# A change to a kernel

A Trainium2 kernel in Tile for eight cores. Each change is traced through the code before it is run; then its result is given, and at the end why.

## The inputs

From the reference program:

~~~python
kernel_name = 'mk_seq_postln_d1_jaxref_r4_3f31a7'
_drawn_inputs = setup_float32
def setup_float32(seed: int=0):
    np.random.seed(seed)
    _w = jnp.asarray
    def _L0_attn_setup():
        import math
        import jax, jax.numpy as jnp
        import numpy as np
        NUM_HEADS = 32
        HIDDEN = 1024
        HEAD_DIM = HIDDEN // NUM_HEADS
        NEG_INF = -1e+30
        def _alibi_slopes(n: int) -> jnp.ndarray:
            cp2 = 2 ** math.floor(math.log2(n))
            base = 2.0 ** (-2.0 ** (-(math.log2(cp2) - 3)))
            slopes = base ** np.arange(1, cp2 + 1, dtype=np.float64)
            if cp2 != n:
                extra_base = 2.0 ** (-2.0 ** (-(math.log2(2 * cp2) - 3)))
                rem = min(cp2, n - cp2)
                extra = extra_base ** np.arange(1, 1 + 2 * rem, 2, dtype=np.float64)
                slopes = np.concatenate([slopes, extra])
            return jnp.asarray(slopes, dtype=jnp.float32)
        key = jax.random.key(0)
        k1, k2, k3 = jax.random.split(key, 3)
        B, S = (2, 512)
        hidden_states = jax.random.normal(k1, (B, S, HIDDEN), dtype=jnp.float32)
        Wqkv = jax.random.normal(k2, (HIDDEN, NUM_HEADS * HEAD_DIM + 2 * HEAD_DIM), dtype=jnp.float32) * 0.02
        Wo = jax.random.normal(k3, (HIDDEN, HIDDEN), dtype=jnp.float32) * 0.02
        return {'hidden_states': hidden_states, 'Wqkv': Wqkv, 'Wo': Wo}
    _L0_attn_in = _L0_attn_setup()
    def _L0_ffn_setup():
        import jax, jax.numpy as jnp
        import numpy as np
        GROUP_SIZE = 128
        QMAX = 7.0
        QMIN = -8.0
        def quantize_dequantize(w):
            out_f, in_f = w.shape
            wg = w.reshape(out_f, in_f // GROUP_SIZE, GROUP_SIZE)
            absmax = jnp.max(jnp.abs(wg), axis=-1, keepdims=True)
            scale = absmax / QMAX
            safe_scale = jnp.where(scale > 0, scale, 1.0)
            q = jnp.clip(jnp.round(wg / safe_scale), QMIN, QMAX)
            wq = q * scale
            return wq.reshape(out_f, in_f)
        key = jax.random.key(0)
        k1, k2, k3 = jax.random.split(key, 3)
        B, S, D_IN, D_OUT = (4, 512, 1024, 1024)
        x = jax.random.normal(k1, (B, S, D_IN), dtype=jnp.float32)
        weight = jax.random.normal(k2, (D_OUT, D_IN), dtype=jnp.float32) * 0.02
        bias = jax.random.normal(k3, (D_OUT,), dtype=jnp.float32) * 0.02
        return {'x': x, 'weight': weight, 'bias': bias}
    _L0_ffn_in = _L0_ffn_setup()
    _d = {'L0_attn_hidden_states': _L0_attn_in['hidden_states'], 'L0_attn_Wqkv': _L0_attn_in['Wqkv'], 'L0_attn_Wo': _L0_attn_in['Wo'], 'L0_ffn_weight': _L0_ffn_in['weight'], 'L0_ffn_bias': _L0_ffn_in['bias']}
    _x0 = _d['L0_attn_hidden_states']
    _d['L0_attn_hidden_states'] = jax.random.normal(jax.random.fold_in(jax.random.key(0), 1), (4, 1024, 1024), dtype=_x0.dtype)
    del _x0
    return _d
def setup_float32(seed=0):
    import zlib
    import numpy as np
    out = dict(_drawn_inputs(seed))
    spreads = {}
    factors = {'L0_ffn_bias': 3.407}
    for name, (base, spread) in spreads.items():
        noise = np.random.default_rng([zlib.crc32(name.encode()), seed]).standard_normal(out[name].shape)
        drawn = base * np.exp(spread * noise) if base else spread * noise
        out[name] = jnp.asarray(drawn.astype(out[name].dtype))
    for name, factor in factors.items():
        out[name] = (out[name] * factor).astype(out[name].dtype)
    return out
def setup_inputs():
    return {k: jnp.asarray(v).astype(jnp.bfloat16) for k, v in setup_float32(0).items()}
~~~

## The kernel

This version passes the check below.

~~~python
import math
import ml_dtypes
import numpy as np
import concourse.bass as bass
from concourse import mybir
from concourse.libnrt import PhysicalAddress, get_dma_mask_from_physical, logical_to_physical_core_id
AF = mybir.ActivationFunctionType
ALU = mybir.AluOpType
AX = mybir.AxisListType
ET = mybir.EngineType
BF = mybir.dt.bfloat16
F32 = mybir.dt.float32
I32 = mybir.dt.int32
H = 1024
NHEAD = 32
D = 32
EPS = 1e-5
MAGIC = 12582912.0
NAUG = 3
def input_shard_spec():
    return {
        "L0_attn_hidden_states": (("core_a", "core_b"), None, None),
        "L0_ffn_weight": (("core_a", "core_b", "hbm"), None),
    }
def _slopes():
    base = 2.0 ** (-(2.0 ** (-(math.log2(NHEAD) - 3))))
    return base ** np.arange(1, NHEAD + 1, dtype=np.float64)
def _split(v, n):
    out, rem = [], np.asarray(v, np.float64)
    for _ in range(n):
        p = rem.astype(np.float32).astype(ml_dtypes.bfloat16)
        out.append(p)
        rem = rem - p.astype(np.float64)
    return out
def _tables():
    bf = ml_dtypes.bfloat16
    p = np.arange(128)
    i = np.arange(64)
    par_tab = np.zeros((2, 128, 256), bf)
    for par in range(2):
        own = (p[:64, None] <= i[None, :])
        oth = (p[:64, None] <= i[None, :]) if par == 1 else (p[:64, None] < i[None, :])
        m = np.concatenate([own, oth], 0).astype(np.float32)
        par_tab[par, :, 0:128] = np.concatenate([m, m], 1).astype(bf)
        kloc = np.concatenate([2 * p[:64], 2 * p[:64] + 1 - 2 * par]).astype(np.float32)
        for r in range(4):
            par_tab[par, 32 * r, 128:256] = kloc.astype(bf)
            par_tab[par, 32 * r + 1, 128:256] = kloc.astype(bf)
            par_tab[par, 32 * r + 2:32 * r + 5, 128:256] = bf(1.0)
    s = _slopes()
    t = np.arange(512)
    am = np.zeros((4, 5, NAUG, 512), bf)
    for h in range(4 * NAUG):
        g, r = divmod(h, 4)
        c = max(0.0, 127.0 * s[h] - 60.0)
        hi, lo = _split(np.full(512, s[h]), 2)
        am[r, 0, g], am[r, 1, g] = hi, lo
        shi = hi.astype(np.float64) + lo.astype(np.float64)
        v = _split(-2.0 * shi * t - c, 3)
        for k in range(3):
            am[r, 2 + k, g] = v[k]
    sel = np.zeros((8, 128, 8), np.float32)
    for r in range(8):
        sel[r, :, r] = 1.0
    eh = np.zeros((2, 128, 8, NHEAD - 4 * NAUG), np.float32)
    for par in range(2):
        kloc = np.concatenate([2 * p[:64] + par, 2 * p[:64] + 1 - par])
        k = kloc[:, None] + 128 * np.arange(8)[None, :]
        eh[par] = np.exp(s[None, None, 4 * NAUG:] * (k[:, :, None] - 512.0))
    return eh.reshape(2, 128, -1), par_tab, am.reshape(4, 5, NAUG * 512), np.eye(128, dtype=np.float32).astype(bf), sel
def kernel(tc, ins, outs):
    nc = tc.nc
    x = ins["L0_attn_hidden_states"]
    wqkv = ins["L0_attn_Wqkv"]
    wo = ins["L0_attn_Wo"]
    wf = ins["L0_ffn_weight"]
    bf_ = ins["L0_ffn_bias"]
    out = outs[0]
    eh_np, par_np, am_np, id_np, sel_np = _tables()
    par_d = nc.inline_tensor(par_np, name="partab")
    am_d = nc.inline_tensor(am_np, name="alitab")
    eh_d = nc.inline_tensor(eh_np, name="ehtab")
    id_d = nc.inline_tensor(id_np, name="identab")
    sel_d = nc.inline_tensor(sel_np, name="seltab")
    SC = D ** -0.5
    pid = nc.sync.partition_id()
    par = pid & 1
    with (
        tc.sbuf_pool(name="wts", bufs=1) as wp,
        tc.sbuf_pool(name="work", bufs=2) as wk,
        tc.psum_pool(name="ps_s", bufs=3) as pss,
        tc.psum_pool(name="ps_g", bufs=2) as psg,
    ):
        xo = [wp.tile([128, H], BF, name=f"xo{j}") for j in range(4)]
        xv = x[0].rearrange("(c two) h -> c two h", two=2)
        wkv = wp.tile([128, 8, 64], BF, name="wkv")
        wq = wp.tile([128, 8, H], BF, name="wq")
        wos = wp.tile([128, 8, H], BF, name="wos")
        ident = wp.tile([128, 128], BF, name="ident")
        ptab = wp.tile([128, 256], BF, name="ptab")
        am = wp.tile([128, NAUG, 512], BF, name="am")
        eh = wp.tile([128, 8, NHEAD - 4 * NAUG], F32, name="eh")
        vh = wp.tile([128, 8, NHEAD - 4 * NAUG, 33], BF, name="vh")
        sel = wp.tile([128, 8], F32, name="sel")
        wsh = wk.tile([128, 8, 128], BF, name="wsh", tag="rq")
        bb = wp.tile([128, H], BF, name="bb")
        wqv = wqkv[:, :].rearrange("(t p) n -> p t n", p=128)
        nc.scalar.dma_start(out=ident[:], in_=id_d[:, :])
        for j in range(4):
            nc.sync.dma_start(out=xo[j][:], in_=xv[128 * j:128 * j + 128, bass.ds(par, 1), :])
            if j == 0:
                nc.sync.dma_start(out=wkv[:], in_=wqv[:, :, H:H + 64])
        nc.sync.dma_start(out=wq[:, :, 0:256], in_=wqv[:, :, 0:256])
        nc.sync.dma_start(out=ptab[:], in_=par_d[bass.ds(par, 1), :, :])
        for r in range(4):
            nc.sync.dma_start(out=am[32 * r:32 * r + 5, :, :], in_=am_d[r])
        nc.sync.dma_start(out=eh[:], in_=eh_d[bass.ds(par, 1), :, :])
        nc.sync.dma_start(out=sel[:], in_=sel_d[bass.ds(pid, 1), :, :])
        nc.sync.dma_start(out=wq[:, :, 256:512], in_=wqv[:, :, 256:512])
        ones = wp.tile([128, 1], BF, name="ones")
        nc.vector.memset(ones[:], 1.0)
        dum = wp.tile([128, 1], F32, name="dum")
        nc.vector.memset(dum[:], 1.0)
        nc.scalar.activation(dum[:], dum[:], AF.Exp)
        def rsqrt(y, v):
            e = nc.gpsimd
            yi, t = y.bitcast(I32), wk.tile([128, 2], F32, name="nwt", bufs=3)
            e.tensor_scalar(out=yi, in0=v.bitcast(I32), scalar1=-0.5, scalar2=float(0x5F3759DF), op0=ALU.mult, op1=ALU.add)
            for _ in range(2):
                e.tensor_scalar(out=t[:, 0:1], in0=y, scalar1=y, scalar2=v, op0=ALU.mult, op1=ALU.mult)
                e.tensor_scalar(out=t[:, 1:2], in0=t[:, 0:1], scalar1=-0.5, scalar2=1.5, op0=ALU.mult, op1=ALU.add)
                e.tensor_tensor(out=y, in0=y, in1=t[:, 1:2], op=ALU.mult)
        vv = wp.tile([128, 8, 32], BF, name="vv")
        krv = wk.tile([128, 8, 64], BF, name="krv", tag="rT")
        wall = wp.tile([128, 8, 8, 128], BF, name="wall")
        every = [wp.tile([128, 8, H], BF, name=f"every{j}") for j in range(4)]
        fin = xo
        xT = wp.tile([128, 8, 512], BF, name="xT")
        kt = wp.tile([128, 8, 128], BF, name="kt")
        va = wp.tile([128, 8, 33], BF, name="va")
        qt = [wp.tile([128, 512], BF, name=f"qt{g}") for g in range(8)]
        NP = 3
        pt = [wp.tile([128, 4, H], BF, name=f"pt{i}") for i in range(NP)]
        for i in range(NP):
            nc.gpsimd.memset(pt[i][:, :, 0:64], 0.0)
        nc.gpsimd.memset(va[:, :, 32:33], 1.0)
        with tc.collective(replica_groups=[list(range(8))], shared_outs=[krv[:], vv[:], wall[:]] + [e[:] for e in every], sems=14) as cc, tc.manual_schedule(engines={ET.PE, ET.DVE}):
            k_sem, w_sem, v_sem = cc.sems[0], cc.sems[1], cc.sems[6]
            wz = wk.tile([128, 512], BF, name="wz", tag="at")
            nc.vector.memset(wz[:], 0.0)
            wps = pss.tile([128, 512], F32, name="wps", tag="s")
            for i in range(8):
                nc.tensor.matmul(wps[:], wz[:, 0:128], wz[:], start=True, stop=True)
            wk4 = wk.tile([128, 8, 4, 32], BF, name="wk4", tag="aT")
            nc.vector.tensor_copy(wk4[:], wkv[:, :, None, 0:32].broadcast_to([128, 8, 4, 32]))
            kvp = pss.tile([128, 2, 512], F32, name="kvp", tag="s")
            vpt = pss.tile([64, 8, 32], F32, name="vpt", tag="s")
            vps = vpt[:]
            def kvproj(j):
                for t in range(8):
                    nc.tensor.matmul(kvp[:, 0, 128 * j:128 * j + 128], wk4[:, t, :, :].rearrange("p a b -> p (a b)"), xT[:, t, 128 * j:128 * j + 128], start=(j == 0 and t == 0), stop=(t == 7), skip_group_check=True)
            def vproj():
                for kb in range(8):
                    for t in range(8):
                        nc.tensor.matmul(vps[:, kb, :], xT[:, t, 64 * kb:64 * kb + 64], wkv[:, t, 32:64], start=(kb == 0 and t == 0), stop=(t == 7), skip_group_check=True)
            for j in range(4):
                tp = psg.tile([128, 8, 128], BF, name="tp", tag="gen")
                for t in range(8):
                    nc.tensor.transpose(tp[:, t, :], xo[j][:, 128 * t:128 * t + 128], ident[:])
                eng = nc.vector.tensor_copy if j % 2 == 0 else nc.scalar.copy
                eng(xT[:, :, 128 * j:128 * j + 128], tp[:])
                if j > 0:
                    kvproj(j - 1)
            kvproj(3)
            qp0 = psg.tile([128, 128], F32, name="qp0", tag="gen")
            for t in range(8):
                nc.tensor.matmul(qp0[:], wq[:, t, 0:128], xT[:, t, 384:512], start=(t == 0), stop=(t == 7))
            nc.scalar.copy(qt[0][:, 384:512], qp0[:])
            vproj()
            kto = wk.tile([128, 8, 64], BF, name="kto", tag="rT")
            nc.vector.tensor_scalar(out=kto[:], in0=kvp[:, 0, :].rearrange("p (a b) -> p a b", a=8), scalar1=SC, scalar2=None, op0=ALU.mult)
            nc.scalar.copy(vv[0:64], vps)
            nc.vector.tensor_copy(kt[:, :, 0:64], kto[:])
            for arm in tc.SwitchCoreId([ET.Pool], n=128):
                dst = PhysicalAddress.from_phys(logical_to_physical_core_id(arm.logical ^ 1))
                mask = get_dma_mask_from_physical(arm.pa.phys, dst.phys)
                n = bin(get_dma_mask_from_physical(dst.phys, arm.pa.phys)).count("1")
                cc.remote_dma(krv[:], kto[:], remote_sem=k_sem, pid=dst.pnc, routing_id=dst.rid, dma_engine_mask=mask)
                cc.remote_dma(vv[64:128], vv[0:64], remote_sem=v_sem, pid=dst.pnc, routing_id=dst.rid, dma_engine_mask=mask)
                cc.wait_inc(k_sem, n, acquire=[krv[:]])
                cc.wait_inc(v_sem, n, acquire=[vv[64:128]])
            nc.vector.tensor_copy(kt[:, :, 64:128], krv[:])
            nc.gpsimd.tensor_copy(va[:, :, 0:32], vv[:])
            nc.vector.tensor_copy(wsh[:, 0:1, 0:1], krv[:, 0:1, 0:1])
            nc.sync.dma_start(out=wsh[:], in_=wf[:, :].rearrange("p (g i) -> p g i", g=8))
            for h0 in (512, 768):
                nc.vector.tensor_copy(wq[:, 0:1, h0:h0 + 1], krv[:, 0:1, 0:1])
                nc.sync.dma_start(out=wq[:, :, h0:h0 + 256], in_=wqv[:, :, h0:h0 + 256])
            nc.vector.tensor_copy(wos[:, 0:1, 0:1], krv[:, 0:1, 0:1])
            nc.sync.dma_start(out=wos[:], in_=wo[:, :].rearrange("(t p) n -> p t n", p=128))
            nc.sync.dma_start(out=bb[:], in_=bf_[None, :].broadcast_to([128, H]))
            def qproj(g, c0, c1):
                st = {}
                def piece(t):
                    if t == 0:
                        st["qp"] = psg.tile([128, c1 - c0], F32, name="qp", tag="gen")
                    for t_ in ((t, t + 1) if c1 - c0 > 128 else (t, t + 1, t + 2, t + 3)):
                        nc.tensor.matmul(st["qp"][:], wq[:, t_, 128 * g:128 * g + 128], xT[:, t_, c0:c1], start=(t_ == 0), stop=(t_ == 7))
                    if t_ == 7:
                        nc.vector.tensor_copy(qt[g][:, c0:c1], st["qp"][:])
                if c1 - c0 > 128:
                    return [(0.4, lambda t=t: piece(t)) for t in range(0, 8, 2)]
                return [(0.27, lambda t=t: piece(t)) for t in range(0, 8, 4)]
            def vheads(g):
                h0 = 4 * (g - NAUG)
                nc.gpsimd.tensor_tensor(out=vh[:, :, h0:h0 + 4, :], in0=va[:, :, None, :].broadcast_to([128, 8, 4, 33]), in1=eh[:, :, h0:h0 + 4, None].broadcast_to([128, 8, 4, 33]), op=ALU.mult)
            def wprep():
                amx = wk.tile([128, 8], F32, name="amx", bufs=1)
                scl = wk.tile([128, 8], F32, name="scl", bufs=1)
                saf = wk.tile([128, 8], F32, name="saf", bufs=1)
                wf32 = wk.tile([128, 8, 128], F32, name="wf32", tag="u")
                ws = wk.tile([128, 1], F32, name="ws", bufs=1)
                idw = wk.tile([128, 8, 128], F32, name="idw", tag="u")
                wc = wk.tile([128, 8, 128], BF, name="wc", tag="aT")
                wT = wk.tile([128, H], BF, name="wT", tag="rT")
                def scales():
                    nc.vector.tensor_reduce(out=amx[:], in_=wsh[:], axis=AX.X, op=ALU.max, apply_absolute_value=True)
                    nc.vector.tensor_scalar(out=scl[:], in0=amx[:], scalar1=1.0 / 7.0, scalar2=None, op0=ALU.mult)
                    nc.vector.tensor_scalar(out=saf[:], in0=scl[:], scalar1=0.0, scalar2=None, op0=ALU.is_le)
                    nc.vector.tensor_tensor(out=saf[:], in0=saf[:], in1=scl[:], op=ALU.add)
                    nc.vector.reciprocal(saf[:], saf[:])
                    nc.gpsimd.tensor_tensor(out=wf32[:], in0=wsh[:], in1=saf[:, :, None].broadcast_to([128, 8, 128]), op=ALU.mult)
                def rounds():
                    nc.vector.tensor_scalar(out=wf32[:], in0=wf32[:], scalar1=MAGIC, scalar2=MAGIC, op0=ALU.add, op1=ALU.subtract)
                    nc.vector.tensor_scalar(out=wf32[:], in0=wf32[:], scalar1=7.0, scalar2=-8.0, op0=ALU.min, op1=ALU.max)
                    nc.gpsimd.tensor_tensor(out=wf32[:], in0=wf32[:], in1=scl[:, :, None].broadcast_to([128, 8, 128]), op=ALU.mult)
                    nc.gpsimd.tensor_tensor(out=idw[:], in0=ident[:, None, :].broadcast_to([128, 8, 128]), in1=sel[:, :, None].broadcast_to([128, 8, 128]), op=ALU.mult)
                def sums():
                    nc.vector.tensor_reduce(out=ws[:], in_=wf32[:], axis=AX.XY, op=ALU.add)
                    nc.vector.tensor_scalar(out=ws[:], in0=ws[:], scalar1=-1.0 / H, scalar2=-1.0 / H, op0=ALU.mult, op1=ALU.add)
                def centre():
                    nc.vector.scalar_tensor_tensor(out=wc[:], in0=wf32[:], scalar=ws[:, 0:1], in1=idw[:], op0=ALU.add, op1=ALU.add)
                def share():
                    wtp = psg.tile([128, 8, 128], BF, name="wtp", tag="gen")
                    for t in range(8):
                        nc.tensor.transpose(wtp[:, t, :], wc[:, t, :], ident[:])
                    nc.vector.tensor_copy(wT[:], wtp[:].rearrange("p a b -> p (a b)"))
                    inc = cc.remote_dma_broadcast_einops(wall[:].rearrange("p r i o -> p r (i o)"), wT[:], remote_sem=w_sem, repeat="R p f -> S p R f")
                    cc.wait_inc(w_sem, inc, acquire=[wall[:]])
                return [(-1, f) for f in (scales, rounds, sums, centre)] + [(0.53, share)]
            npt = [0]
            def attention(j, g, at):
                P = pt[npt[0] % NP]
                npt[0] += 1
                blocks = [(2 * j + 1, 64, 64)] + [(kb, 0, 128) for kb in range(2 * j, -1, -1)]
                units, cur, width = [], [], 0
                for b in blocks:
                    if width + b[2] > 512:
                        units.append(cur)
                        cur, width = [], 0
                    cur.append(b)
                    width += b[2]
                units.append(cur)
                def scores(u, col):
                    n = sum(b[2] for b in u)
                    sp = [pss.tile([128, 2, 512], F32, name="sp", tag="s") for _ in range(2)]
                    o = 0
                    for bi, (kb, c0, w) in enumerate(u):
                        c = 128 * j + c0
                        for r in range(4):
                            nc.tensor.matmul(sp[r // 2][:, r % 2, o:o + w], kt[32 * r:32 * r + 32, kb, :], qt[g][32 * r:32 * r + 32, c:c + w], start=(bi == 0), stop=(g >= NAUG), skip_group_check=True)
                        if g < NAUG:
                            for r in range(4):
                                nc.tensor.matmul(sp[r // 2][:, r % 2, o:o + w], ptab[32 * r:32 * r + 5, 128:256], am[32 * r:32 * r + 5, g, c - 64 * kb:c - 64 * kb + w], start=False, stop=True, skip_group_check=True)
                        o += w
                    for a in range(2):
                        nc.scalar.activation(P[:, 2 * a:2 * a + 2, col:col + n], sp[a][:, :, 0:n], AF.Exp)
                nb = len(blocks)
                st = {}
                def pvs(b0, b1):
                    if b0 == 0:
                        st["pv"] = psg.tile([128, 4, 33], F32, name="pv", tag="gen")
                    pv = st["pv"]
                    for r in range(4):
                        for bi in range(b0, b1):
                            kb = blocks[bi][0]
                            mv = va[:, kb, :] if g < NAUG else vh[:, kb, 4 * (g - NAUG) + r, :]
                            nc.tensor.matmul(pv[:, r, :], P[:, r, 128 * bi:128 * bi + 128], mv, start=(r == 0 and bi == 0), stop=(bi == nb - 1), skip_group_check=True)
                    if b1 == nb:
                        rc = wk.tile([128, 4, 1], F32, name="rc", bufs=3)
                        nc.vector.reciprocal(rc[:], pv[:, :, 32:33])
                        nc.vector.tensor_tensor(out=at[:, g, :].rearrange("p (r d) -> p r d", r=4), in0=pv[:, :, 0:32], in1=rc[:].broadcast_to([128, 4, 32]), op=ALU.mult)
                def mask():
                    nc.vector.tensor_tensor(out=P[:, :, 64:192], in0=P[:, :, 64:192], in1=ptab[:, None, 0:128].broadcast_to([128, 4, 128]), op=ALU.mult)
                steps, col, b0 = [], 64, 0
                for u in units:
                    steps.append((lambda u=u, col=col: scores(u, col), mask if b0 == 0 else None, lambda b0=b0, b1=b0 + len(u): pvs(b0, b1)))
                    col += sum(b[2] for b in u)
                    b0 += len(u)
                return steps, P
            def post(j, at):
                st = {}
                def tr():
                    tp = psg.tile([128, 8, 128], BF, name="atp", tag="gen")
                    for t in range(8):
                        nc.tensor.transpose(tp[:, t, :], at[:, t, :], ident[:])
                    st["aT"] = wk.tile([128, 8, 128], BF, name="aT")
                    nc.vector.tensor_copy(st["aT"][:], tp[:])
                    st["rT"] = wk.tile([128, 8, 128], BF, name="rT")
                    st["rq"] = wk.tile([128, 8, 128], BF, name="rq")
                def wo_b(ho):
                    if ho % 4 == 0:
                        st["rp"] = psg.tile([128, 4, 128], F32, name="rp", tag="gen")
                    rp = st["rp"]
                    for t in range(8):
                        nc.tensor.matmul(rp[:, ho % 4, :], wos[:, t, 128 * ho:128 * ho + 128], st["aT"][:, t, :], start=(t == 0), stop=(t == 7), skip_group_check=True)
                    if ho % 4 == 3:
                        sl = slice(ho - 3, ho + 1)
                        nc.vector.tensor_tensor(out=st["rT"][:, sl, :], in0=rp[:], in1=xT[:, sl, 128 * j:128 * j + 128], op=ALU.add)
                        eng = nc.gpsimd if ho == 3 else nc.vector
                        eng.tensor_tensor(out=st["rq"][:, sl, :], in0=st["rT"][:, sl, :], in1=st["rT"][:, sl, :], op=ALU.mult)
                def stats():
                    sp_ = psg.tile([128, 2], F32, name="stp", tag="gen")
                    for k, src in enumerate((st["rT"], st["rq"])):
                        for t in range(8):
                            nc.tensor.matmul(sp_[:, k:k + 1], src[:, t, :], ones[:], start=(k == 0 and t == 0), stop=(t == 7), skip_group_check=True)
                    mv = wk.tile([128, 2], F32, name="mv")
                    nc.vector.tensor_scalar(out=mv[:], in0=sp_[:], scalar1=1.0 / H, scalar2=None, op0=ALU.mult)
                    v = wk.tile([128, 4], F32, name="vv")
                    nc.gpsimd.tensor_tensor(out=v[:, 0:1], in0=mv[:, 0:1], in1=mv[:, 0:1], op=ALU.mult)
                    nc.gpsimd.tensor_scalar(out=v[:, 1:2], in0=mv[:, 1:2], scalar1=EPS, scalar2=v[:, 0:1], op0=ALU.add, op1=ALU.subtract)
                    rstd = wk.tile([128, 1], F32, name="rstd")
                    rsqrt(rstd[:], v[:, 1:2])
                    nc.gpsimd.tensor_tensor(out=v[:, 2:3], in0=v[:, 1:2], in1=rstd[:], op=ALU.mult)
                    nc.gpsimd.tensor_scalar(out=v[:, 3:4], in0=v[:, 1:2], scalar1=EPS, scalar2=None, op0=ALU.mult)
                    st["v"] = v
                    st["u"] = wk.tile([128, 2, 512], F32, name="u")
                    st["bs"] = wk.tile([128, 2, 6], F32, name="bs")
                def ffn_q(q):
                    hh = q // 4
                    if q % 4 == 0:
                        st["up"] = psg.tile([128, 512], F32, name="up", tag="gen")
                    up = st["up"]
                    for t in range(2 * (q % 4), 2 * (q % 4) + 2):
                        nc.tensor.matmul(up[:], st["rT"][:, t, :], wall[:, 4 * hh:4 * hh + 4, t, :], start=(t == 0), stop=(t == 7))
                    if q % 4 == 3:
                        nc.vector.scalar_tensor_tensor(out=st["u"][:, hh, :], in0=bb[:, 512 * hh:512 * hh + 512], scalar=st["v"][:, 2:3], in1=up[:], op0=ALU.mult, op1=ALU.add)
                        nc.vector.bn_stats(st["bs"][:, hh, :], st["u"][:, hh, :])
                def ln():
                    ag = wk.tile([128, 2], F32, name="ag")
                    nc.vector.bn_aggr(ag[:], st["bs"][:].rearrange("p a b -> p (a b)"))
                    w = wk.tile([128, 3], F32, name="w3")
                    nc.gpsimd.tensor_tensor(out=w[:, 0:1], in0=ag[:, 1:2], in1=st["v"][:, 3:4], op=ALU.add)
                    rsqrt(w[:, 1:2], w[:, 0:1])
                    nc.gpsimd.tensor_scalar(out=w[:, 2:3], in0=ag[:, 0:1], scalar1=-1.0, scalar2=w[:, 1:2], op0=ALU.mult, op1=ALU.mult)
                    nc.scalar.activation(fin[j][:], st["u"][:].rearrange("p a b -> p (a b)"), AF.Identity, bias=w[:, 2:3], scale=w[:, 1:2])
                def send():
                    sem = cc.sems[2 + j]
                    for arm in tc.SwitchCoreId([ET.Pool, ET.SP], n=128):
                        r = arm.logical % 8
                        if r != 0:
                            dst = PhysicalAddress.from_phys(logical_to_physical_core_id(arm.logical - r))
                            mask = get_dma_mask_from_physical(arm.pa.phys, dst.phys)
                            cc.remote_dma(every[j][:, r, :], fin[j][:], remote_sem=sem, pid=dst.pnc, routing_id=dst.rid, dma_engine_mask=mask)
                        else:
                            n = sum(bin(get_dma_mask_from_physical(logical_to_physical_core_id(arm.logical + s), arm.pa.phys)).count("1") for s in range(1, 8))
                            for s in range(8):
                                if s == 1:
                                    cc.wait_inc(sem, n, acquire=[every[j][:]])
                                ov = out[s // 2].rearrange("(c two) h -> c two h", two=2)
                                nc.sync.dma_start(out=ov[128 * j:128 * j + 128, s % 2, :], in_=fin[j][:] if s == 0 else every[j][:, s, :])
                return ([(0.53, tr), (0, None)] + [(0.53, lambda q=q: wo_b(q)) for q in range(8)] + [(0, None), (0.5, stats)]
                        + [(0.53, lambda q=q: ffn_q(q)) for q in range(8)] + [(0, ln), (0, send)])
            def post_last(at):
                j = 0
                rp = pss.tile([128, 8, 128], F32, name="rp0", tag="s")
                aT = wk.tile([128, 8, 128], BF, name="aT")
                rT = wk.tile([128, 8, 128], BF, name="rT")
                rq = wk.tile([128, 8, 128], BF, name="rq")
                def res():
                    for ho in range(8):
                        nc.tensor.matmul(rp[:, ho, :], ident[:], xT[:, ho, 0:128], start=(ho % 4 == 0), stop=False, skip_group_check=True)
                def tr(g):
                    tp = psg.tile([128, 128], BF, name="atp0", tag="gen")
                    nc.tensor.transpose(tp[:], at[:, g, :], ident[:])
                    nc.vector.tensor_copy(aT[:, g, :], tp[:])
                def wo_g(g):
                    for ho in range(8):
                        nc.tensor.matmul(rp[:, ho, :], wos[:, g, 128 * ho:128 * ho + 128], aT[:, g, :], start=False, stop=(g == 7), skip_group_check=True)
                def tail(plast):
                    nc.scalar.activation(dum[:], plast[:, 0, 64:65], AF.Sqrt)
                    nc.vector.tensor_copy(rT[:, 0:4, :], rp[:, 0:4, :])
                    nc.scalar.copy(rT[:, 4:8, :], rp[:, 4:8, :])
                    nc.vector.tensor_tensor(out=rq[:, 0:4, :], in0=rT[:, 0:4, :], in1=rT[:, 0:4, :], op=ALU.mult)
                    nc.scalar.activation(rq[:, 4:8, :], rT[:, 4:8, :], AF.Square)
                    sp_ = pss.tile([128, 2], F32, name="stp0", tag="s")
                    ups = [psg.tile([128, 512], F32, name="up0", tag="gen") for _ in range(2)] + [pss.tile([128, 2, 512], F32, name="up1", tag="s") for _ in range(2)]
                    v = wk.tile([128, 4], F32, name="vv")
                    mv = wk.tile([128, 2], F32, name="mv")
                    u = wk.tile([128, 4, 256], F32, name="u")
                    bs = wk.tile([128, 4, 6], F32, name="bs0")
                    for q in range(4):
                        up = ups[q][:, 0:256] if q < 2 else ups[q][:, 0, 0:256]
                        for t in range(8):
                            nc.tensor.matmul(up, rT[:, t, :], wall[:, 2 * q:2 * q + 2, t, :], start=(t == 0), stop=(t == 7))
                        if q == 0:
                            for k, src in enumerate((rT, rq)):
                                for t in range(8):
                                    nc.tensor.matmul(sp_[:, k:k + 1], src[:, t, :], ones[:], start=(k == 0 and t == 0), stop=(t == 7), skip_group_check=True)
                            nc.vector.tensor_scalar(out=mv[:], in0=sp_[:], scalar1=1.0 / H, scalar2=None, op0=ALU.mult)
                            nc.vector.tensor_tensor(out=v[:, 0:1], in0=mv[:, 0:1], in1=mv[:, 0:1], op=ALU.mult)
                            nc.vector.scalar_tensor_tensor(out=v[:, 1:2], in0=mv[:, 1:2], scalar=EPS, in1=v[:, 0:1], op0=ALU.add, op1=ALU.subtract)
                            nc.scalar.activation(v[:, 2:3], v[:, 1:2], AF.Sqrt)
                            nc.vector.tensor_scalar(out=v[:, 3:4], in0=v[:, 1:2], scalar1=EPS, scalar2=None, op0=ALU.mult)
                        nc.vector.scalar_tensor_tensor(out=u[:, q, :], in0=bb[:, 256 * q:256 * q + 256], scalar=v[:, 2:3], in1=up, op0=ALU.mult, op1=ALU.add)
                        nc.vector.bn_stats(bs[:, q, :], u[:, q, :])
                    ag = wk.tile([128, 2], F32, name="ag")
                    nc.vector.bn_aggr(ag[:], bs[:].rearrange("p a b -> p (a b)"))
                    w = wk.tile([128, 3], F32, name="w3")
                    nc.scalar.activation(w[:, 0:1], ag[:, 1:2], AF.Sqrt, bias=v[:, 3:4])
                    nc.vector.reciprocal(w[:, 1:2], w[:, 0:1])
                    nc.vector.scalar_tensor_tensor(out=w[:, 2:3], in0=ag[:, 0:1], scalar=-1.0, in1=w[:, 1:2], op0=ALU.mult, op1=ALU.mult)
                    nc.scalar.activation(fin[0][:, 512:1024], u[:, 2:4, :].rearrange("p a b -> p (a b)"), AF.Identity, bias=w[:, 2:3], scale=w[:, 1:2])
                    nc.vector.tensor_scalar(out=fin[0][:, 0:512], in0=u[:, 0:2, :].rearrange("p a b -> p (a b)"), scalar1=ag[:, 0:1], scalar2=w[:, 1:2], op0=ALU.subtract, op1=ALU.mult)
                    for arm in tc.SwitchCoreId([ET.Pool, ET.SP], n=128):
                        r = arm.logical % 8
                        if r != 0:
                            dst = PhysicalAddress.from_phys(logical_to_physical_core_id(arm.logical - r))
                            mask = get_dma_mask_from_physical(arm.pa.phys, dst.phys)
                            cc.remote_dma(every[j][:, r, :], fin[j][:], remote_sem=cc.sems[6 + r], pid=dst.pnc, routing_id=dst.rid, dma_engine_mask=mask)
                        else:
                            for s in range(8):
                                if s:
                                    n = bin(get_dma_mask_from_physical(logical_to_physical_core_id(arm.logical + s), arm.pa.phys)).count("1")
                                    cc.wait_inc(cc.sems[6 + s], n, acquire=[every[j][:, s, :]])
                                ov = out[s // 2].rearrange("(c two) h -> c two h", two=2)
                                nc.sync.dma_start(out=ov[128 * j:128 * j + 128, s % 2, :], in_=fin[j][:] if s == 0 else every[j][:, s, :])
                return res, tr, wo_g, tail
            fill, nslot, after = [], [1], []
            def slot():
                budget = sum(max(c, 0) for c, _ in fill) / max(nslot[0], 1) + 0.13
                nslot[0] -= 1
                while fill and (fill[0][0] <= budget or nslot[0] <= 0):
                    c, f = fill.pop(0)
                    if c < 0:
                        after.append(f)
                        continue
                    budget -= c
                    if f is None:
                        if nslot[0] > 0:
                            break
                        continue
                    f()
            late = None
            for j in (3, 2, 1, 0):
                at = wk.tile([128, 8, 128], BF, name="at")
                nu = 2 if j >= 2 else 1
                if j == 0:
                    res, tr0, wo0, tail = post_last(at)
                for g in range(8):
                    steps, P = attention(j, g, at)
                    if j == 3 and g == 0:
                        wp_ = wprep()
                        vheads(3)
                        vheads(4)
                        extra = [wp_[0:1], [(0, lambda: vheads(5))], wp_[1:2], [(0, lambda: vheads(6)), (0, lambda: vheads(7))], wp_[2:3], wp_[3:4], wp_[4:5], []]
                        fill += qproj(1, 384, 512) + qproj(2, 384, 512)
                        for k in range(8):
                            if k + 3 < 8:
                                fill += qproj(k + 3, 384, 512)
                            fill += qproj(k, 0, 384) + extra[k]
                        nslot[0] = 15
                    for s_, mask_, pv_ in steps:
                        s_()
                        if late is not None:
                            if late[2] is not None:
                                late[2]()
                            slot()
                            late[0]()
                            for f in after:
                                f()
                            after.clear()
                            if late[1] is not None:
                                fill += late[1]
                                nslot[0] = 8 * nu - 1 - (j == 0)
                        late = (pv_, None, mask_)
                    if j == 0:
                        if g == 0:
                            res()
                        if g >= 2:
                            wo0(g - 2)
                        if g >= 1:
                            tr0(g - 1)
                    if g == 7 and j:
                        late = (late[0], post(j, at), late[2])
            late[2]()
            late[0]()
            for _, f in fill:
                if f is not None:
                    f()
            wo0(6)
            tr0(7)
            wo0(7)
            tail(P)
~~~

## The check

Each version is built for the chip and then run in the instruction-level simulator with its race detector on. The run must end, and the outputs must be finite and agree with the reference within bounds. A version can fail by a data race, a semaphore race, a deadlock, NaN or inf, wrong values, a read of memory that it has not written, or a refusal by the build. The simulator fills memory that was never written with NaN and refuses most reads of bytes that still belong to an earlier tile. Tile gives a tile its slot at its first write; tiles of one tag take their slots in the order in which the code first writes them, while other ready work may be reordered; a deadlock over slots is found when the kernel is built. The race detector takes semaphore waits and drains, with what follows from them, as order. Queue order serves between TensorE's matmuls and transposes, except in the row-tile case below; on another engine it does not order a compute instruction's write after an earlier compute instruction's read, whatever the distance. It also counts as data races, when nothing orders them, two engines on one PSUM bank and 32-partition quadrant, reads included; two matmuls from different row tiles of one tiling mode into one bank and quadrant; and two Pool instructions in which different Q7 cores both read or both write the same 16 partitions, the cores being counted from each operand's start partition. A wait on an engine's compute instruction covers its earlier compute instructions. Most reads of SBUF or PSUM bytes last written under another tensor's name are refused, padding included.

## Change 1, to the kernel above

~~~diff
--- before.py
+++ after.py
@@ -201,16 +201,14 @@
             nc.sync.dma_start(out=bb[:], in_=bf_[None, :].broadcast_to([128, H]))
             def qproj(g, c0, c1):
                 st = {}
-                def piece(t):
-                    if t == 0:
+                def piece(t0, t1):
+                    if t0 == 0:
                         st["qp"] = psg.tile([128, c1 - c0], F32, name="qp", tag="gen")
-                    for t_ in ((t, t + 1) if c1 - c0 > 128 else (t, t + 1, t + 2, t + 3)):
-                        nc.tensor.matmul(st["qp"][:], wq[:, t_, 128 * g:128 * g + 128], xT[:, t_, c0:c1], start=(t_ == 0), stop=(t_ == 7))
-                    if t_ == 7:
+                    for t in range(t0, t1):
+                        nc.tensor.matmul(st["qp"][:], wq[:, t, 128 * g:128 * g + 128], xT[:, t, c0:c1], start=(t == 0), stop=(t == 7))
+                    if t1 == 8:
                         nc.vector.tensor_copy(qt[g][:, c0:c1], st["qp"][:])
-                if c1 - c0 > 128:
-                    return [(0.4, lambda t=t: piece(t)) for t in range(0, 8, 2)]
-                return [(0.27, lambda t=t: piece(t)) for t in range(0, 8, 4)]
+                return lambda: piece(0, 4), lambda: piece(4, 8)
             def vheads(g):
                 h0 = 4 * (g - NAUG)
                 nc.gpsimd.tensor_tensor(out=vh[:, :, h0:h0 + 4, :], in0=va[:, :, None, :].broadcast_to([128, 8, 4, 33]), in1=eh[:, :, h0:h0 + 4, None].broadcast_to([128, 8, 4, 33]), op=ALU.mult)
@@ -223,8 +221,9 @@
                 idw = wk.tile([128, 8, 128], F32, name="idw", tag="u")
                 wc = wk.tile([128, 8, 128], BF, name="wc", tag="aT")
                 wT = wk.tile([128, H], BF, name="wT", tag="rT")
+                def absmax():
+                    nc.vector.tensor_reduce(out=amx[:], in_=wsh[:], axis=AX.X, op=ALU.max, apply_absolute_value=True)
                 def scales():
-                    nc.vector.tensor_reduce(out=amx[:], in_=wsh[:], axis=AX.X, op=ALU.max, apply_absolute_value=True)
                     nc.vector.tensor_scalar(out=scl[:], in0=amx[:], scalar1=1.0 / 7.0, scalar2=None, op0=ALU.mult)
                     nc.vector.tensor_scalar(out=saf[:], in0=scl[:], scalar1=0.0, scalar2=None, op0=ALU.is_le)
                     nc.vector.tensor_tensor(out=saf[:], in0=saf[:], in1=scl[:], op=ALU.add)
@@ -232,6 +231,7 @@
                     nc.gpsimd.tensor_tensor(out=wf32[:], in0=wsh[:], in1=saf[:, :, None].broadcast_to([128, 8, 128]), op=ALU.mult)
                 def rounds():
                     nc.vector.tensor_scalar(out=wf32[:], in0=wf32[:], scalar1=MAGIC, scalar2=MAGIC, op0=ALU.add, op1=ALU.subtract)
+                def clips():
                     nc.vector.tensor_scalar(out=wf32[:], in0=wf32[:], scalar1=7.0, scalar2=-8.0, op0=ALU.min, op1=ALU.max)
                     nc.gpsimd.tensor_tensor(out=wf32[:], in0=wf32[:], in1=scl[:, :, None].broadcast_to([128, 8, 128]), op=ALU.mult)
                     nc.gpsimd.tensor_tensor(out=idw[:], in0=ident[:, None, :].broadcast_to([128, 8, 128]), in1=sel[:, :, None].broadcast_to([128, 8, 128]), op=ALU.mult)
@@ -247,7 +247,7 @@
                     nc.vector.tensor_copy(wT[:], wtp[:].rearrange("p a b -> p (a b)"))
                     inc = cc.remote_dma_broadcast_einops(wall[:].rearrange("p r i o -> p r (i o)"), wT[:], remote_sem=w_sem, repeat="R p f -> S p R f")
                     cc.wait_inc(w_sem, inc, acquire=[wall[:]])
-                return [(-1, f) for f in (scales, rounds, sums, centre)] + [(0.53, share)]
+                return absmax, scales, rounds, clips, sums, centre, share
             npt = [0]
             def attention(j, g, at):
                 P = pt[npt[0] % NP]
@@ -369,8 +369,11 @@
                                     cc.wait_inc(sem, n, acquire=[every[j][:]])
                                 ov = out[s // 2].rearrange("(c two) h -> c two h", two=2)
                                 nc.sync.dma_start(out=ov[128 * j:128 * j + 128, s % 2, :], in_=fin[j][:] if s == 0 else every[j][:, s, :])
-                return ([(0.53, tr), (0, None)] + [(0.53, lambda q=q: wo_b(q)) for q in range(8)] + [(0, None), (0.5, stats)]
-                        + [(0.53, lambda q=q: ffn_q(q)) for q in range(8)] + [(0, ln), (0, send)])
+                wo_ = [lambda q=q: wo_b(q) for q in range(8)]
+                ff = [lambda q=q: ffn_q(q) for q in range(8)]
+                if j == 3:
+                    return [[tr], wo_[0:1], wo_[1:2], wo_[2:4], wo_[4:5], wo_[5:6], wo_[6:8], [stats] + ff[0:1], ff[1:2], ff[2:4], ff[4:5], ff[5:6], ff[6:8], [ln, send]]
+                return [[tr], wo_[0:2], wo_[2:4], wo_[4:8], [stats] + ff[0:2], ff[2:4], ff[4:8], [ln, send]]
             def post_last(at):
                 j = 0
                 rp = pss.tile([128, 8, 128], F32, name="rp0", tag="s")
@@ -436,69 +439,59 @@
                                 ov = out[s // 2].rearrange("(c two) h -> c two h", two=2)
                                 nc.sync.dma_start(out=ov[128 * j:128 * j + 128, s % 2, :], in_=fin[j][:] if s == 0 else every[j][:, s, :])
                 return res, tr, wo_g, tail
-            fill, nslot, after = [], [1], []
+            fill = []
             def slot():
-                budget = sum(max(c, 0) for c, _ in fill) / max(nslot[0], 1) + 0.13
-                nslot[0] -= 1
-                while fill and (fill[0][0] <= budget or nslot[0] <= 0):
-                    c, f = fill.pop(0)
-                    if c < 0:
-                        after.append(f)
-                        continue
-                    budget -= c
-                    if f is None:
-                        if nslot[0] > 0:
-                            break
-                        continue
+                for f in fill.pop(0) if fill else []:
                     f()
             late = None
             for j in (3, 2, 1, 0):
                 at = wk.tile([128, 8, 128], BF, name="at")
-                nu = 2 if j >= 2 else 1
                 if j == 0:
                     res, tr0, wo0, tail = post_last(at)
                 for g in range(8):
                     steps, P = attention(j, g, at)
                     if j == 3 and g == 0:
-                        wp_ = wprep()
-                        vheads(3)
-                        vheads(4)
-                        extra = [wp_[0:1], [(0, lambda: vheads(5))], wp_[1:2], [(0, lambda: vheads(6)), (0, lambda: vheads(7))], wp_[2:3], wp_[3:4], wp_[4:5], []]
-                        fill += qproj(1, 384, 512) + qproj(2, 384, 512)
-                        for k in range(8):
-                            if k + 3 < 8:
-                                fill += qproj(k + 3, 384, 512)
-                            fill += qproj(k, 0, 384) + extra[k]
-                        nslot[0] = 15
+                        wprep_ = wprep()
+                        fill = [[f] for k in range(2, 8) for f in qproj(k, 0, 512)] + [[f] for k in range(2) for f in qproj(k, 0, 384)]
+                        fill[1] += [lambda: vheads(3)]
+                        fill[2] += [lambda: vheads(4)]
+                        fill[5] += [lambda: vheads(5)]
+                        fill[7] += [lambda: vheads(6)]
+                        fill[9] += [lambda: vheads(7)]
+                        after = dict(zip((2, 3, 5, 6, 9, 10, 12), wprep_))
+                        n = 0
                     for s_, mask_, pv_ in steps:
                         s_()
-                        if late is not None:
+                        if late is None:
+                            for f in qproj(1, 384, 512):
+                                f()
+                        else:
                             if late[2] is not None:
                                 late[2]()
                             slot()
                             late[0]()
-                            for f in after:
-                                f()
-                            after.clear()
+                            n += 1
+                            if n in after:
+                                after[n]()
                             if late[1] is not None:
                                 fill += late[1]
-                                nslot[0] = 8 * nu - 1 - (j == 0)
                         late = (pv_, None, mask_)
                     if j == 0:
                         if g == 0:
                             res()
+                        if g >= 3:
+                            wo0(g - 3)
                         if g >= 2:
-                            wo0(g - 2)
-                        if g >= 1:
-                            tr0(g - 1)
+                            tr0(g - 2)
                     if g == 7 and j:
                         late = (late[0], post(j, at), late[2])
             late[2]()
             late[0]()
-            for _, f in fill:
-                if f is not None:
-                    f()
+            while fill:
+                slot()
+            wo0(5)
+            tr0(6)
+            tr0(7)
             wo0(6)
-            tr0(7)
             wo0(7)
             tail(P)
~~~

### Trace

1. Hunks in order.
   - `qproj`: two callables of four K-tiles each; touches `psg` tag "gen", `wq`, `xT`, `qt`.
   - `wprep`: splits out `absmax` and `clips` and returns a bare tuple; touches `amx`, `scl`, `saf`, `wf32`, `idw`, and tags "u", "aT", "rT".
   - `post`: returns lists of callables, 14 for j=3, otherwise 8.
   - `slot`: pops one list per call.
   - Main loop: explicit `fill`, a dict `after` keyed by `n`, `qproj(1, 384, 512)` in the first step, and `vheads` attached to entries.
   - j=0: `wo0` and `tr0` lag one more head; the tail order changes.

2. Steps per j. For j=3 the widths are 64+128·3=448, then 512: two units, 16 steps. For j=2: 448 and 256, also 16 steps. For j=1 the width is 448 and for j=0 it is 192: 8 steps each. `fill` starts with 6·2+2·2=16 entries. Step 0 of j=3 has `late is None` and pops nothing, so step i pops entry i-1. Steps 1..15 pop entries 0..14, and entry 15 goes at step 0 of j=2.

3. Is each `qt[g]` written before its scores, given that `s_()` precedes `slot()`? `qproj(1, 384, 512)` runs in step 0; g=1 starts at step 2. `qproj(2, 0, 512)` is entries 0,1; g=2 at step 4 follows entries 0..2. g=4 at step 8 needs entry 5 and follows 0..6. g=7 at step 14 needs entry 11 and follows 0..12. For j=2, g=0 reads columns 256:384 from entries 12,13, popped at steps 13,14. g=1 of j=2 starts at its step 2, after entry 15. For g=0 at j=3, columns 384:512 come from `qp0`. Every read has an earlier writer.

4. Is the wider `qp` legal? [128, 512] F32 is 2048 bytes, one bank; N=512 matches the limit the Trainium skill gives for one matmul output. The chain has `start=(t == 0)`, `stop=(t == 7)` over two pieces in one tile alone in its bank, so no other `start` clears its bits.

5. Can "gen" (two slots) lock up in j=3? Odd step: the first half opens `qp`, then `pvs(0,4)` opens `pv`. Even step: the second half closes `qp`, then `pvs(4,8)` closes `pv`. At most two are live. `share` runs at n=12, in step 12, after entry 11 closes `qp` and the late pv closes g=5: `wtp` finds both slots free. Step 0's `qp` closes at once.

6. j=2 with `post(3)`, entries 0..13 at steps 1..14. Step 1: `tr` takes and frees `atp`, then pv opens. Step 2: ho=0 opens `rp`; pv closes. Step 3: ho=1; pv opens. Step 4: ho=2,3 close `rp`; pv closes. Steps 5, 6, 7: ho=4, 5, 6+7, with `rp` closed at step 7 before pv g=3 opens.

7. Step 8 is the tight place: `[stats] + ff[0:1]` runs while pv g=3 is open. `stp` takes the second slot, and `up` needs a third tile. Does it block on pv, which closes only later on PE? `stp` is released by the DVE read into `mv`, and DVE has no queued item there that needs later PE work, so `up` can take that slot if slots come from a free pool and not strict rotation. The passing code answers this. Its first slot, with budget about 1.27, runs qproj 1 and qproj 2 at 384:512, and pv g=0 then opens. Its second runs qproj 3 and then the first piece of `qproj(0, 0, 384)` with that pv still open, which strict rotation would have blocked. So a freed slot is reusable while the other is held. Steps 9 to 14: ff1; ff2,3 close `up`; ff4; ff5; ff6,7; then `ln`, `send`. Never more than two live.

8. `post(2)` has 8 entries: steps 1..7 of j=1 and step 0 of j=0. Each pv opens and closes within a step, so one `rp` or `up` plus one pv fits. At step 5, `stp` is freed before `up`. `fill` is empty before each append at step 0. `post(1)` uses steps 1..7 of j=0, and `[ln, send]` remains for `while fill`.

9. j=0: at g the loop runs `wo0(g - 3)`, then `tr0(g - 2)`. `at[:, g-2, :]` is written by the late pv in step g-1. g=2: `tr0(0)`. g=3: `wo0(0)`, `tr0(1)`. g=7: `wo0(4)`, `tr0(5)`. After the loop: pv of g=7, `wo0(5)`, `tr0(6)`, `tr0(7)`, `wo0(6)`, `wo0(7)`. Each index 0..7 appears once, transpose first, and `stop` falls on the last. `atp0` beside an open `rp` or `up` makes two; the pv has closed by then.

10. `rp0` is opened by `res()` after step g=0, leaving two "s" slots for the two `sp` tiles, which ACT's Exp frees each step. In `tail`, the copies out of `rp0` precede the later "s" tiles. No wait cycle appears.

11. `after`: n=2 `absmax`, 3 `scales`, 5 `rounds`, 6 `clips`, 9 `sums`, 10 `centre`, 12 `share`. `amx` is written before `scl`, both clip bounds follow the rounding, `idw` is written in `clips` before `centre`, and `wT` is sent before `wall` is read at step 8 of j=2. All seven pair up in `zip`, and `n` reaches 12 within j=3.

12. `vheads`: g=3 at step 2, first read by the late pv at step 7; g=4 at step 3, read at 9; g=5 at step 6, read at 11; g=6 at step 8, read at 13; g=7 at step 10, read at 15. All come after `va` and `eh` in code, and Tile adds the cross-engine waits. Operands start at partition 0 on Pool, with no PSUM operand.

13. SBUF tags. "aT": `wk4`, `wc`, then posts 3, 2, 1, then `post_last`'s at `tr0(0)`, after post(1)'s `tr` at step 1; the slot two back (post(2)'s) is finished by j=1 step 4. "at": at(1) first written at j=1 step 1, after `tr` of post(3); at(0) at j=0 step 1, after `tr` of post(2). "u" and "rq" keep their order. Sends use sems 5, 4, 3, and the tail 7..13; no increment moves to another semaphore.

14. Python: every `fill` entry is a list of callables, the added lambdas take constants, `q=q` binds, and each `qproj` call has its own `st`. `n` in `scores` and `send` is local, so the counter is safe.

15. Weighing: no read precedes its writer, no tile is left open across a needed slot, and no semaphore count changes. The riskiest new access is `up` opened directly after `stp` with pv held, closed by `nc.vector.tensor_scalar(out=mv[:], in0=sp_[:], ...)` releasing the slot. The forecast is that the version passes.

Verdict before the run: it passes the check (chance of passing: 92 in 100).

### Result

The version passed the check.

## Why change 1 passed

A near version deadlocked:

~~~text
concourse.bass_interp.DeadlockException: Deadlock detected!
Tile wtp_1493 (needed by I-1494, InstMatmult from kernel.py::246) is waiting for a slot of tag 'gen' of pool 'ps_g' (bufs=2); all of that tag's slots are held by pv_1476, qp_1471.
If the tiles on a line above must be live at the same time, raise bufs= for their tag or give some of them another tag.
Core 0, ins I-1495, InstMatmult from kernel.py::246 deadlocked waiting for instruction I-1494, InstMatmult from kernel.py::246 to start in instruction I-1495
Core 0, ins I-1496, InstMatmult from kernel.py::246 deadlocked waiting for instruction I-1494, InstMatmult from kernel.py::246 to start in instruction I-1496
[cut]
~~~

From that version to this one:

~~~diff
--- before.py
+++ after.py
@@ -459,5 +459,5 @@
                         fill[7] += [lambda: vheads(6)]
                         fill[9] += [lambda: vheads(7)]
-                        after = dict(zip((2, 3, 5, 6, 9, 10, 11), wprep_))
+                        after = dict(zip((2, 3, 5, 6, 9, 10, 12), wprep_))
                         n = 0
                     for s_, mask_, pv_ in steps:
~~~

The place most easily broken is where `share` opens `wtp` in tag "gen" of `ps_g`, which has two slots. In j=3 each `qproj(k, 0, 512)` spans an odd and an even step, and so does each head's `pv`: `pvs(0, 4)` opens it and `pvs(4, 8)` closes it. After an odd step's `late[0]()` both slots are therefore held; after an even step's, neither is.

`n` equals the step number when `after[n]()` runs. The printed line `after = dict(zip((2, 3, 5, 6, 9, 10, 12), wprep_))` puts `share` at n=12: entry 11 has ended qproj 7 and its DVE copy reads `qp`, and the late call has ended g=5's `pv`. Both slots come free without any later TensorE work.

With 11 in place of 12, `share` follows entry 10, the first half of qproj 7, and g=5's `pvs(0, 4)`. The message names just those holders: `wtp_1493` waits while "all of that tag's slots are held by pv_1476, qp_1471". TensorE is under `tc.manual_schedule`, so the matmuls that would finish both tiles stay behind `wtp`'s transposes.

The deciding rule, that a tile waits at its first write for a free slot of its tag, comes from the message; the order comes from the code. The near version yields no program, so nothing of it reaches a chip.

The trace in hindsight. Step 5 decided it: it placed `share` at n=12 with entry 11 closing `qp` and the late call closing g=5, and set the odd and even steps apart. The near run confirms that the odd placement has no slot. Step 7 inferred reuse of a freed slot from the passing kernel; its budget of about 1.27 and its tile order recount correctly. The pass settles that doubt for `stp` and `up` beside `pv`, which step 15 ranked as the riskiest access; the near run puts the sharper edge at `wtp`. No verdict rested on left-out lines.

To carry over. When a hand-made schedule inserts a tile of a shared two-slot PSUM tag between split accumulations, list the tiles open at that exact step: one step earlier or later can decide between a free tag and a deadlock.
